# A change to a kernel

A Trainium2 kernel in raw Bass. Each change is traced through the code before it is run; then its result is given, and at the end why.

## The inputs

From the reference program:

~~~python
kernel_name = 'mk_adaln_ffn_d1_seqx_r2_c54201'
_drawn_inputs = setup_inputs
def setup_inputs(seed: int=0):
    np.random.seed(seed)
    _w = jnp.asarray
    def _rec_inputs():
        import jax
        import jax.numpy as jnp
        _rk = jax.random.key(seed)
        x = -0.000125 + 0.9999 * jax.random.normal(jax.random.fold_in(_rk, 1), (8, 512, 1024), jnp.float32)
        _lenS = 512 - jax.random.randint(jax.random.fold_in(_rk, 7), (8,), 0, max(1, 512 // 4) + 1, jnp.int32)
        _lenS2 = 512 - jax.random.randint(jax.random.fold_in(_rk, 8), (8,), 0, max(1, 512 // 4) + 1, jnp.int32)
        cond_2048 = 0.000782532 + 0.100527 * jax.random.normal(jax.random.fold_in(_rk, 11), (8, 1024), jnp.float32)
        return (x, cond_2048)
    x, cond_2048 = _rec_inputs()
    def _L0_cond_setup():
        import jax, jax.numpy as jnp
        import numpy as np
        key = jax.random.key(seed)
        k1, k2, k3 = jax.random.split(key, 3)
        B, L, D, K = (4, 2048, 1024, 4)
        x = jax.random.normal(k1, (B, L, D), dtype=jnp.float32)
        w = jax.random.normal(k2, (K, 1, D), dtype=jnp.float32) * 0.1
        b = jax.random.normal(k3, (D,), dtype=jnp.float32) * 0.1
        return {'x': x, 'w': w, 'b': b}
    _L0_cond_all = _L0_cond_setup()
    _L0_cond_in = {k: v for k, v in _L0_cond_all.items() if k in ('b',)}
    del _L0_cond_all
    def _L0_ffn_setup():
        import jax, jax.numpy as jnp
        import numpy as np
        B, S, H, E = (2, 2048, 1024, 8)
        key = jax.random.key(seed)
        k1, k2, k3 = jax.random.split(key, 3)
        x = jax.random.normal(k1, (B, S, H), dtype=jnp.float32)
        w_router = jax.random.normal(k2, (E, H), dtype=jnp.float32) * (1.0 / np.sqrt(H))
        w_experts = jax.random.normal(k3, (E, H, H), dtype=jnp.float32) * (1.0 / np.sqrt(H))
        return {'x': x, 'w_router': w_router, 'w_experts': w_experts}
    _L0_ffn_all = _L0_ffn_setup()
    _L0_ffn_in = {k: v for k, v in _L0_ffn_all.items() if k in ('w_router', 'w_experts')}
    del _L0_ffn_all
    return {'x': x, 'cond_2048': cond_2048, 'L0_cond_b': _L0_cond_in['b'], 'L0_ffn_w_router': _L0_ffn_in['w_router'], 'L0_ffn_w_experts': _L0_ffn_in['w_experts']}
def setup_inputs(seed=0):
    import zlib
    import numpy as np
    out = dict(_drawn_inputs(seed))
    spreads = {}
    factors = {}
    for name, (base, spread) in spreads.items():
        noise = np.random.default_rng([zlib.crc32(name.encode()), seed]).standard_normal(out[name].shape)
        drawn = base * np.exp(spread * noise) if base else spread * noise
        out[name] = jnp.asarray(drawn.astype(out[name].dtype))
    for name, factor in factors.items():
        out[name] = (out[name] * factor).astype(out[name].dtype)
    return out
~~~

## The kernel

This version passes the check below. Lines that stand in the diff are not repeated here, as marked.

~~~python
from contextlib import ExitStack
import numpy as np
import concourse.bass as bass
from concourse import mybir
ALU = mybir.AluOpType
# ... lines 6 to 11 stand in the diff
P = 128
BATCH, SEQ, H, TAPS, EXPERTS = 8, 512, 1024, 8, 8
# ... lines 14 to 31 stand in the diff
C_TILE = C_SLOT + SLOTS
C_ROW = C_TILE + TILES
C_SPLIT = C_ROW + 1
N_CONST = C_SPLIT + TILES
def shape_constants():
    c = np.zeros((P, N_CONST), np.float32)
    c[:, C_IDENT:C_IDENT + P] = np.eye(P)
    c[:, C_BEFORE:C_BEFORE + P] = np.triu(np.ones((P, P)), 1)
    c[:, C_ONES:C_ONES + P] = 1.0
    c[:, C_IOTA:C_IOTA + P] = np.arange(P)
    c[:, C_FIRST:C_FIRST + EXPERTS] = EXPERTS - np.arange(EXPERTS)
    c[:, C_SLOT:C_SLOT + SLOTS] = np.arange(SLOTS)
    c[:, C_TILE:C_TILE + TILES] = np.arange(TILES) + 1
    c[:, C_ROW] = np.arange(P)
# ... lines 46 to 62 stand in the diff
        def sb(name, shape, dt=F32):
            return ctx.enter_context(nc.sbuf_tensor(name, shape, dt))
# ... lines 65 to 81 stand in the diff
        chosen = sb("chosen", [P, TILES, EXPERTS])
        scan = sb("scan", [P, 2, TILES, EXPERTS])
        small = sb("small", [P, 6, EXPERTS])
        many = sb("many", [P, EXPERTS, TILES])
        pos = sb("pos", [P, TILES])
        pos_i = sb("pos_i", [P, 3, TILES], I32)
# ... lines 88 to 116 stand in the diff
        turned = sem("turned")
        turn_copied = sem("turn_copied")
        logit_done = sem("logit_done")
        y_out = [sem(f"y_out{n}") for n in range(2)]
        route_step = sem("route_step")
        chosen_ready = sem("chosen_ready")
        ranked = sem("ranked")
        hot_ready = sem("hot_ready")
# ... lines 125 to 215 stand in the diff
                for k in range(RING):
# ... lines 217 to 241 stand in the diff
                ins.then_inc(route_step, 1)
                dve.wait_ge(route_step, steps[0])
            def per_token(a):
# ... lines 245 to 251 stand in the diff
            step(nc.vector.tensor_tensor(pick[:, :, :], pick[:, :, :], per_tile(cst[:, C_FIRST:C_FIRST + EXPERTS]), ALU.mult))
            step(nc.vector.tensor_reduce(top[:, :], pick[:, :, :], AX.X, ALU.max))
            step(nc.vector.tensor_scalar(top[:, :], top[:, :], 1.0, None, ALU.max))
            nc.vector.tensor_tensor(chosen[:, :, :], per_token(top[:, :]), per_tile(cst[:, C_FIRST:C_FIRST + EXPERTS]),
# ... lines 256 to 263 stand in the diff
                step(nc.vector.tensor_tensor(scan[:, 1 - src, d:], scan[:, src, d:], scan[:, src, :TILES - d], ALU.add))
                src, d = 1 - src, 2 * d
            count = scan[:, src, TILES - 1]
# ... lines 267 to 286 stand in the diff
            step(nc.vector.tensor_reduce(pos[:, :], pick[:, :, :], AX.X, ALU.add))
            step(nc.vector.tensor_copy(pos_i[:, 0, :], pos[:, :]))
            step(nc.vector.tensor_scalar(pos_i[:, 1, :], pos_i[:, 0, :], P - 1, None, ALU.bitwise_and))
            step(nc.vector.tensor_scalar(pos_i[:, 2, :], pos_i[:, 0, :], 7, None, ALU.logical_shift_right))
            step(nc.vector.tensor_tensor(row_hot, pos_i[:, 1, :].unsqueeze(2).to_broadcast([P, TILES, P]),
                                         cst[:, C_IOTA:C_IOTA + P].unsqueeze(1).to_broadcast([P, TILES, P]), ALU.is_equal))
            step(nc.vector.tensor_tensor(slot_eq, pos_i[:, 2, :].unsqueeze(2).to_broadcast([P, TILES, SLOTS]),
                                         cst[:, C_SLOT:C_SLOT + SLOTS].unsqueeze(1).to_broadcast([P, TILES, SLOTS]),
                                         ALU.is_equal))
            nc.vector.tensor_scalar(slot_hot[:, :, 0:SLOTS], slot_eq, cst[:, C_ROW:C_ROW + 1], None, ALU.mult
                                    ).then_inc(hot_ready, 1)
# ... lines 298 to 308 stand in the diff
            step(nc.vector.scalar_tensor_tensor(out=ids[:, 3, :], in0=ids[:, 1, :], scalar=float(P), in1=ids[:, 0, :],
# ... lines 310 to 367 stand in the diff
                mm = nc.tensor.matmul(ids_ps, row_hot[:, t, :], slot_hot[:, t, :], start=(t == 0), stop=(t == TILES - 1))
# ... lines 369 to 398 stand in the diff
                gemm(0, k, True)
            with pe.Fori(1, ROUNDS - 1) as i:
                for k in range(RING):
                    turn(i + (k + 1) // RING, (k + 1) % RING, False)
                    gemm(i, k, False)
            for k in range(RING):
                if k + 1 < RING:
                    turn(ROUNDS - 1, k + 1, False)
                gemm(ROUNDS - 1, k, False)
        @block.gpsimd
# ... lines 409 to 422 stand in the diff
                at = bass.IndirectOffsetOnAxis(ap=idx[:, k:k + 1].bitcast(U32), axis=0)
                nc.gpsimd.indirect_dma_start(y_row[:, k, :], None, y_dram, at, bounds_check=last_token,
                                             oob_is_err=False).then_inc(y_got[k], 16)
                nc.gpsimd.indirect_dma_start(x_row[:, k, :], None, x_rows, at, bounds_check=last_token,
                                             oob_is_err=False).then_inc(x_got[k], 16)
            def scatter(i, k):
                pool.wait_ge(res_done, i * RING + k + 1)
                pool.sem_inc(scatter_issued, 1)
                at = bass.IndirectOffsetOnAxis(ap=idx[:, k:k + 1].bitcast(U32), axis=0)
# ... lines 432 to 444 stand in the diff
                scatter(i - 1, 1)
                gather(i, 1, False)
                scatter(i - 1, 2)
                gather(i, 2, False)
                scatter(i, 0)
            scatter(ROUNDS - 1, 1)
            scatter(ROUNDS - 1, 2)
            for k in range(RING):
                pool.wait_ge(row_out[k], 16 * ROUNDS)
def kernel(x, cond_2048, L0_cond_b, L0_ffn_w_router, L0_ffn_w_experts):
    import numpy as _np
    import concourse.bacc as _bacc
    from concourse import mybir as _mybir
# ... lines 458 to 464 stand in the diff
        "router": _np.asarray(L0_ffn_w_router).reshape(EXPERTS, HC, P).transpose(2, 1, 0),
        "experts": _np.asarray(L0_ffn_w_experts).reshape(EXPERTS, H, HC, P).transpose(0, 3, 2, 1),
        "consts": shape_constants(),
    }
    arrays = {k: _np.ascontiguousarray(v) for k, v in arrays.items()}
    nc = _bacc.Bacc("TRN2", target_bir_lowering=False, num_devices=1)
    args = [nc.dram_tensor(k, v.shape, _mybir.dt.from_np(v.dtype), kind="ExternalInput").ap() for k, v in arrays.items()]
    out = nc.dram_tensor("out", (TOKENS, H), _mybir.dt.float32, kind="ExternalOutput").ap()
    build(nc, *args, out)
    r = _run(nc, [arrays], core_ids=[0])
    return r.results[0]["out"].reshape(BATCH, SEQ, H)
~~~

## The check

Each version is built for the chip and then run in the instruction-level simulator with its race detector on. The run must end, and the outputs must be finite and agree with the reference within bounds. A version can fail by a data race, a semaphore race, a deadlock, NaN or inf, wrong values, a read of memory that it has not written, or a refusal by the build. The simulator fills memory that was never written with NaN and refuses most reads of bytes that still belong to an earlier tile.

## Change 1, to the kernel above

~~~diff
--- before.py
+++ after.py
@@ -6,6 +6,7 @@
 ACT = mybir.ActivationFunctionType
 AX = mybir.AxisListType
 F32 = mybir.dt.float32
+F32R = mybir.dt.float32r
 BF16 = mybir.dt.bfloat16
 I32 = mybir.dt.int32
 U32 = mybir.dt.uint32
@@ -14,18 +15,27 @@
 TOKENS = BATCH * SEQ
 HC = H // P
 TILES = TOKENS // P
-TPB = SEQ // P
 PAD = TAPS - 1
 HALF = 512
+GROUP = 2
+GROUPS = BATCH // GROUP
+TPG = GROUP * SEQ // P
 SLOTS = (TOKENS + EXPERTS * (P - 1)) // P
 RING = 3
 ROUNDS = SLOTS // RING
 assert ROUNDS * RING == SLOTS
+HI, LO = 0, 1
 WBUFS = 2
-PE_TAPS = [list(range(3 if c % 2 == 0 else 2)) for c in range(HC)]
-DVE_TAPS = [[k for k in range(TAPS) if k not in PE_TAPS[c]] for c in range(HC)]
-N_DIAG = max(len(t) for t in PE_TAPS)
-CONV_BANKS = 3
+RAW = 4
+W_SIZE = 2 * HC * H
+PE_COUNT = [4, 0, 0, 4, 4, 0, 2, 4]
+PE_TAPS = [list(range(n)) for n in PE_COUNT]
+ACT_TAP = TAPS - 1
+DVE_TAPS = [[k for k in range(TAPS) if k >= n and (n or k != ACT_TAP)] for n in PE_COUNT]
+PE_CHUNKS = [c for c in range(HC) if PE_COUNT[c]]
+N_PE = len(PE_CHUNKS)
+DIAG = {ck: n for n, ck in enumerate((c, k) for c in range(HC) for k in PE_TAPS[c])}
+LAG = 4
 C_IDENT, C_BEFORE, C_ONES, C_IOTA = 0, P, 2 * P, 3 * P
 C_FIRST = 4 * P
 C_SLOT = C_FIRST + EXPERTS
@@ -46,17 +56,18 @@
     c[:, C_SPLIT:C_SPLIT + TILES] = P * np.arange(TILES)
     return c
 def dve_schedule():
+    lanes = [[(c, k) for c in range(n, HC, 2) for k in DVE_TAPS[c]] for n in range(2)]
     order, last, done = [], {}, {}
-    for c in range(0, HC, 2):
-        for n in range(max(len(DVE_TAPS[c]), len(DVE_TAPS[c + 1]))):
-            for cc in (c, c + 1):
-                if n < len(DVE_TAPS[cc]):
-                    order.append((cc, DVE_TAPS[cc][n], last.get(cc)))
-                    last[cc] = len(order) - 1
-                    done[cc] = len(order)
+    for n in range(max(map(len, lanes))):
+        for lane in lanes:
+            if n < len(lane):
+                c, k = lane[n]
+                order.append((c, k, last.get(c)))
+                last[c] = len(order) - 1
+                done[c] = len(order)
     return order, done
 DVE_ORDER, DVE_DONE = dve_schedule()
-DVE_PER_BATCH = len(DVE_ORDER)
+DVE_PER_GROUP = len(DVE_ORDER)
 def build(nc, x_t, x_rows, conv_w, conv_b, router, experts, consts, out):
     ctx = ExitStack()
     with ctx:
@@ -65,17 +76,26 @@
         def sem(name):
             return ctx.enter_context(nc.semaphore(name))
         y_dram = nc.dram_tensor("y_dram", [TOKENS, H], F32, kind="Internal").ap()
+        x_size, y_size = HC * GROUP * (PAD + SEQ), HC * GROUP * SEQ
+        w_at = -(-nc.sbuf_base // 32) * 32
+        w_all = sb("w_all", [P, max(WBUFS * W_SIZE, (WBUFS - 1) * W_SIZE + x_size + y_size)], F32R)
+        assert nc.sbuf_base >= w_at + 4 * WBUFS * W_SIZE
+        conv_at = w_at + 4 * (WBUFS - 1) * W_SIZE
+        x_sb = nc.alloc_sbuf_tensor_at("x_sb", [P, HC, GROUP, PAD + SEQ], F32, offset=conv_at)
+        y_t = nc.alloc_sbuf_tensor_at("y_t", [P, HC, GROUP, SEQ], F32, offset=conv_at + 4 * x_size)
+        w_raw = sb("w_raw", [P, RAW, H])
+        rows = sb("rows", [P, 2 * RING, H])
+        y_row, x_row = rows[:, 0:RING, :], rows[:, RING:2 * RING, :]
+        stage = [rows[:, 2 * n:2 * n + 2, :].rearrange("p a n -> p (a n)").rearrange("p (j n) -> p j n", j=TPG)
+                 for n in range(2)]
+        ys_at = -(-nc.sbuf_base // 32) * 32
+        ys = sb("ys", [P, 2, RING, HC, P], F32R)
+        assert len(DIAG) * P <= 2 * RING * HC * P and nc.sbuf_base >= ys_at + 4 * 2 * RING * HC * P
+        diag = nc.alloc_sbuf_tensor_at("diag", [P, len(DIAG), P], F32, offset=ys_at)
         cst = sb("cst", [P, N_CONST])
         taps = sb("taps", [P, HC, TAPS])
         bias = sb("bias", [P, HC])
         wr = sb("wr", [P, HC, EXPERTS])
-        diag = sb("diag", [P, HC, N_DIAG, P])
-        x_sb = sb("x_sb", [P, 2, HC, PAD + SEQ])
-        y_t = sb("y_t", [P, 2, HC, SEQ])
-        y_row = sb("y_row", [P, RING, H])
-        x_row = sb("x_row", [P, RING, H])
-        ys_t = sb("ys_t", [P, RING, HC, P])
-        w_sb = sb("w_sb", [P, WBUFS, HC, H])
         logits = sb("logits", [P, TILES, EXPERTS])
         top = sb("top", [P, TILES])
         pick = sb("pick", [P, TILES, EXPERTS])
@@ -88,29 +108,31 @@
         slot_cmp = sb("slot_cmp", [P, SLOTS, EXPERTS])
         slot_f = sb("slot_f", [P, SLOTS])
         slot_expert = sb("slot_expert", [P, SLOTS], I32)
-        slot_end = sb("slot_end", [P, EXPERTS], I32)
+        slot_first = sb("slot_first", [P, SLOTS], I32)
         ids = sb("ids", [P, 4, SLOTS])
         ids_i = sb("ids_i", [P, SLOTS], I32)
         idx = sb("idx", [P, RING], I32)
+        w_sb = w_all[:, 0:WBUFS * W_SIZE]
         ident = cst[:, C_IDENT:C_IDENT + P]
-        x_flat = x_sb[:, :, :, :].rearrange("p a c s -> p (a c s)")
+        x_flat = x_sb[:, :, :, :].rearrange("p c b s -> p (c b s)")
         nA, nB = TILES * P // 2, TILES * SLOTS
         row_hot = x_flat[:, 0:nA].bitcast(BF16).rearrange("p (t r) -> p t r", t=TILES)
         slot_hot = x_flat[:, nA:nA + nB].bitcast(BF16).rearrange("p (t s) -> p t s", t=TILES)
         slot_eq = x_flat[:, nA + nB:nA + 2 * nB].rearrange("p (t s) -> p t s", t=TILES)
         ps = ctx.enter_context(nc.psum_tensor("ps", [P, 8, HALF], F32))
-        conv_ps = [ps[:, n, :] for n in range(CONV_BANKS)]
-        logit_ps = ps[:, 3, 0:TILES * EXPERTS].rearrange("p (t e) -> p t e", t=TILES)
-        rank_ps = ps[:, 4, 0:TILES * EXPERTS].rearrange("p (t e) -> p t e", t=TILES)
-        total_ps = ps[:, 5, 0:TILES * EXPERTS].rearrange("p (t e) -> p t e", t=TILES)
-        ids_ps = ps[:, 3, 0:2 * SLOTS]
+        conv_ps = [ps[:, 2 * n:2 * n + 2, :] for n in range(2)]
+        logit_ps = ps[:, 4, 0:TILES * EXPERTS].rearrange("p (t e) -> p t e", t=TILES)
+        rank_ps = ps[:, 0, 0:TILES * EXPERTS].rearrange("p (t e) -> p t e", t=TILES)
+        total_ps = ps[:, 1, 0:TILES * EXPERTS].rearrange("p (t e) -> p t e", t=TILES)
+        ids_ps = ps[:, 2, 0:2 * SLOTS]
         turn_ps = [ps[:, 6 + h, :] for h in range(2)]
+        turn_both = ps[:, 6:8, :].rearrange("p a n -> p (a n)")
         out_ps = [ps[:, 2 * k:2 * k + 2, :].rearrange("p a n -> p (a n)") for k in range(RING)]
         const_in = sem("const_in")
         diag_ready = sem("diag_ready")
         pads_zero = sem("pads_zero")
         rows_zero = sem("rows_zero")
-        x_in = [sem(f"x_in{n}") for n in range(2)]
+        x_in = [sem(f"x_in{c}") for c in range(HC)]
         conv_mm = sem("conv_mm")
         conv_seed = sem("conv_seed")
         taps_done = sem("taps_done")
@@ -125,91 +147,113 @@
         ids_done = sem("ids_done")
         slots_ready = sem("slots_ready")
         ids_ready = sem("ids_ready")
-        w_in = [sem(f"w_in{n}") for n in range(WBUFS)]
-        w_ready = sem("w_ready")
+        raw_in = [sem(f"raw_in{n}") for n in range(RAW)]
+        w_hi = sem("w_hi")
+        w_split = sem("w_split")
         idx_ready = sem("idx_ready")
         gather_issued = sem("gather_issued")
         scatter_issued = sem("scatter_issued")
         y_got = [sem(f"y_got{n}") for n in range(RING)]
         x_got = [sem(f"x_got{n}") for n in range(RING)]
         ys_turned = sem("ys_turned")
-        ys_ready = sem("ys_ready")
+        ys_hi = sem("ys_hi")
+        ys_lo = sem("ys_lo")
         gemm_done = sem("gemm_done")
         res_done = sem("res_done")
         row_out = [sem(f"row_out{n}") for n in range(RING)]
         block = ctx.enter_context(nc.Block())
-        PAIRS = BATCH // 2
+        def pe_units(g, c):
+            return g * N_PE + sum(m <= c for m in PE_CHUNKS)
         @block.sync
         def _(sp):
-            for dst, src in ((cst[:, :], consts), (taps[:, :, :], conv_w), (bias[:, :], conv_b),
-                             (wr[:, :, :], router)):
+            def load_x(g, c):
+                src = x_t[g, c] if isinstance(g, int) else x_t[bass.ds(g, 1), c].rearrange("g p b s -> (g p) b s")
+                sp.dma_start(x_sb[:, c, :, PAD:], src).then_inc(x_in[c], 16)
+            def load_raw(e, c, first):
+                if not first:
+                    sp.wait_ge(w_split, e * HC + (c + 1 - RAW))
+                src = (experts[e, :, c, :] if isinstance(e, int)
+                       else experts[bass.ds(e, 1), :, c, :].rearrange("e p f -> (e p) f"))
+                sp.dma_start(w_raw[:, c % RAW, :], src).then_inc(raw_in[c % RAW], 16)
+            def store_y(g, m):
+                sp.wait_ge(turn_copied, (g * HC + 2 * m + 2) * 2)
+                sp.dma_start(y_dram[bass.ds(g * (TPG * P), TPG * P), 2 * m * P:(2 * m + 2) * P]
+                             .rearrange("(j p) n -> p j n", p=P), stage[m % 2]).then_inc(y_out[m % 2], 16)
+            for dst, src in ((cst[:, :], consts), (taps[:, :, :], conv_w)):
                 sp.dma_start(dst, src).then_inc(const_in, 16)
-            def load_x(b, n):
-                sp.dma_start(x_sb[:, n, :, PAD:], x_t[bass.ds(b, 1)].rearrange("b p c s -> (b p) c s")
-                             if not isinstance(b, int) else x_t[b]).then_inc(x_in[n], 16)
-            def store_y(b, n):
-                for j in range(TPB):
-                    sp.wait_ge(turn_copied, (b * TPB + j + 1) * 2)
-                    sp.dma_start(y_dram[bass.ds((b * TPB + j) * P, P), :], y_row[:, j % 2, :]).then_inc(y_out[j % 2], 16)
             load_x(0, 0)
-            load_x(1, 1)
-            for e in range(WBUFS):
-                sp.dma_start(w_sb[:, e], experts[e]).then_inc(w_in[e], 16)
-            with sp.Fori(0, PAIRS - 1) as i:
-                for n in range(2):
-                    sp.wait_ge(taps_done, (i * 2 + n + 1) * DVE_PER_BATCH)
-                    load_x(i * 2 + n + 2, n)
-                    store_y(i * 2 + n, n)
-            for n in range(2):
-                store_y(BATCH - 2 + n, n)
-            for e in range(WBUFS):
-                sp.wait_ge(w_in[e], 16)
-                sp.sem_inc(w_ready, 1)
-            sp.wait_ge(slots_ready, 1)
-            with sp.Fori(1, EXPERTS // WBUFS) as i:
-                for n in range(WBUFS):
-                    end = sp.value_load(slot_end[0:1, bass.ds(i * WBUFS + n - WBUFS, 1)], min_val=0, max_val=SLOTS)
-                    sp.wait_ge(gemm_done, end)
-                    sp.dma_start(w_sb[:, n], experts[bass.ds(i * WBUFS + n, 1)].rearrange("e p c f -> (e p) c f")
-                                 ).then_inc(w_in[n], 16)
-                    sp.wait_ge(w_in[n], (i + 1) * 16)
-                    sp.sem_inc(w_ready, 1)
+            for dst, src in ((bias[:, :], conv_b), (wr[:, :, :], router)):
+                sp.dma_start(dst, src).then_inc(const_in, 16)
+            for c in range(1, HC):
+                load_x(0, c)
+            for c in range(RAW):
+                load_raw(0, c, True)
+            with sp.Fori(0, GROUPS - 1) as g:
+                for c in range(HC):
+                    sp.wait_ge(taps_done, g * DVE_PER_GROUP + DVE_DONE[c])
+                    load_x(g + 1, c)
+                    if c % 2 == 1 and c > 2:
+                        store_y(g, (c - 3) // 2)
+                store_y(g, HC // 2 - 1)
+            for m in range(HC // 2):
+                store_y(GROUPS - 1, m)
+            for c in range(RAW, HC):
+                load_raw(0, c, False)
+            with sp.Fori(1, EXPERTS) as e:
+                for c in range(HC):
+                    load_raw(e, c, False)
         @block.scalar
         def _(act):
             act.wait_ge(const_in, 64)
-            def batch(b, n, first):
+            act.wait_ge(pads_zero, 1)
+            def seed(g, c, first):
+                if not first:
+                    act.wait_ge(logit_done, (g - 1) * HC + c + 1)
+                if PE_COUNT[c]:
+                    act.wait_ge(conv_mm, pe_units(g, c))
+                    nc.scalar.activation(y_t[:, c, :, :], conv_ps[PE_CHUNKS.index(c) % 2], ACT.Identity,
+                                         bias=bias[:, c:c + 1]).then_inc(conv_seed, 1)
+                else:
+                    act.wait_ge(x_in[c], (g + 1) * 16)
+                    nc.scalar.activation(y_t[:, c, :, :], x_sb[:, c, :, ACT_TAP:ACT_TAP + SEQ], ACT.Identity,
+                                         bias=bias[:, c:c + 1], scale=taps[:, c, ACT_TAP:ACT_TAP + 1]).then_inc(conv_seed, 1)
+            def copy_out(g, c, first):
+                for h in range(2):
+                    act.wait_ge(turned, (g * HC + c) * 2 + h + 1)
+                    if c % 2 == 0 and h == 0 and not (first and c < 4):
+                        act.wait_ge(y_out[c // 2 % 2], g * 32 + c // 4 * 16)
+                    nc.scalar.copy(stage[c // 2 % 2][:, 4 * h:4 * h + 4, c % 2 * P:(c % 2 + 1) * P],
+                                   turn_ps[h].rearrange("p (j n) -> p j n", j=TPG // 2)).then_inc(turn_copied, 1)
+            for c in range(HC):
+                seed(0, c, True)
+                if c >= LAG:
+                    copy_out(0, c - LAG, True)
+            with act.Fori(1, GROUPS) as g:
                 for c in range(HC):
-                    act.wait_ge(conv_mm, b * HC + c + 1)
-                    if not first:
-                        act.wait_ge(logit_done, (b - 1) * TPB)
-                    nc.scalar.activation(y_t[:, n, c, :], conv_ps[c % CONV_BANKS] if isinstance(b, int) else
-                                         conv_bank(b, c), ACT.Identity, bias=bias[:, c:c + 1]).then_inc(conv_seed, 1)
-            def conv_bank(b, c):
-                return conv_ps[c % CONV_BANKS]
-            def rows(b, n, first):
-                for j in range(TPB):
-                    for h in range(2):
-                        act.wait_ge(turned, (b * TPB + j) * 2 + h + 1)
-                        if h == 0 and not (first and j < 2):
-                            act.wait_ge(y_out[j % 2], ((b * TPB + j) // 2) * 16 if isinstance(b, int)
-                                        else b * (TPB // 2 * 16) + (j // 2) * 16)
-                        nc.scalar.copy(y_row[:, j % 2, h * HALF:(h + 1) * HALF], turn_ps[h]).then_inc(turn_copied, 1)
-            batch(0, 0, True)
-            batch(1, 1, True)
-            rows(0, 0, True)
-            with act.Fori(1, PAIRS) as i:
-                batch(i * 2, 0, False)
-                rows(i * 2 - 1, 1, False)
-                batch(i * 2 + 1, 1, False)
-                rows(i * 2, 0, False)
-            rows(BATCH - 1, 1, False)
+                    seed(g, c, False)
+                    copy_out(g - (c < LAG), (c - LAG) % HC, False)
+            for c in range(LAG, HC):
+                copy_out(GROUPS - 1, c, False)
+            def high(e, buf, c):
+                act.wait_ge(raw_in[c % RAW], (e * (HC // RAW) + (c // RAW + 1)) * 16)
+                nc.scalar.copy(w_sb[:, bass.ds(buf * W_SIZE + c * H, H)], w_raw[:, c % RAW, :]).then_inc(w_hi, 1)
+            for c in range(HC):
+                high(0, 0, c)
+            act.wait_ge(slots_ready, 1)
+            act.wait_ge(ids_ready, 1)
             def slot(i, k, first):
-                for h in range(2):
-                    act.wait_ge(ys_turned, (i * RING + k) * 2 + h + 1)
-                    if not first:
-                        act.wait_ge(gemm_done, i * RING + (k + 1 - RING))
-                    nc.scalar.copy(ys_t[:, k, 4 * h:4 * h + 4, :].rearrange("p c s -> p (c s)"), turn_ps[h]
-                                   ).then_inc(ys_ready, 1)
+                t = i * RING + k
+                act.wait_ge(ys_turned, t + 1)
+                if not first:
+                    act.wait_ge(gemm_done, i * RING + (k + 1 - RING))
+                nc.scalar.copy(ys[:, HI, k, :, :].rearrange("p c s -> p (c s)"), turn_both).then_inc(ys_hi, 1)
+                new = act.value_load(slot_first[0:1, bass.ds(t, 1)], min_val=0, max_val=1)
+                with act.If(new == 1):
+                    e = act.value_load(slot_expert[0:1, bass.ds(t, 1)], min_val=0, max_val=EXPERTS - 2)
+                    if not (first and k == 0):
+                        act.wait_ge(gemm_done, t)
+                    for c in range(HC):
+                        high(e + 1, (e + 1) % WBUFS, c)
             for k in range(RING):
                 slot(0, k, True)
             with act.Fori(1, ROUNDS) as i:
@@ -217,25 +261,27 @@
                     slot(i, k, False)
         @block.vector
         def _(dve):
-            for n in range(2):
-                nc.vector.memset(x_sb[:, n, :, 0:PAD], 0.0).then_inc(pads_zero, 1)
-            nc.vector.memset(y_row[:, 2, :], 0.0).then_inc(rows_zero, 1)
-            nc.vector.memset(x_row[:, :, :], 0.0).then_inc(rows_zero, 1)
+            nc.vector.memset(x_sb[:, :, :, 0:PAD], 0.0).then_inc(pads_zero, 1)
+            nc.vector.memset(rows[:, 4:2 * RING, :], 0.0).then_inc(rows_zero, 1)
             dve.wait_ge(const_in, 64)
-            dve.wait_ge(pads_zero, 2)
-            def batch(b, n, half):
-                dve.wait_ge(x_in[n], (half + 1) * 16)
-                for m, (c, k, before) in enumerate(DVE_ORDER):
+            dve.wait_ge(pads_zero, 1)
+            with dve.Fori(0, GROUPS) as g:
+                for c, k, before in DVE_ORDER:
                     if before is None:
-                        dve.wait_ge(conv_seed, b * HC + c + 1)
+                        dve.wait_ge(x_in[c], (g + 1) * 16)
+                        dve.wait_ge(conv_seed, g * HC + c + 1)
                     else:
-                        dve.wait_ge(taps_done, b * DVE_PER_BATCH + before + 1)
-                    y = y_t[:, n, c, :]
-                    nc.vector.scalar_tensor_tensor(out=y, in0=x_sb[:, n, c, k:k + SEQ], scalar=taps[:, c, k:k + 1],
+                        dve.wait_ge(taps_done, g * DVE_PER_GROUP + before + 1)
+                    y = y_t[:, c, :, :]
+                    nc.vector.scalar_tensor_tensor(out=y, in0=x_sb[:, c, :, k:k + SEQ], scalar=taps[:, c, k:k + 1],
                                                    in1=y, op0=ALU.mult, op1=ALU.add).then_inc(taps_done, 1)
-            with dve.Fori(0, PAIRS) as i:
-                for n in range(2):
-                    batch(i * 2 + n, n, i)
+            def low(e, buf, c):
+                dve.wait_ge(w_hi, e * HC + c + 1)
+                nc.vector.tensor_tensor(w_sb[:, bass.ds(buf * W_SIZE + (HC + c) * H, H)], w_raw[:, c % RAW, :],
+                                        w_sb[:, bass.ds(buf * W_SIZE + c * H, H)].bitcast(F32), ALU.subtract
+                                        ).then_inc(w_split, 1)
+            for c in range(HC):
+                low(0, 0, c)
             steps = [0]
             def step(ins):
                 steps[0] += 1
@@ -245,7 +291,7 @@
                 return a.unsqueeze(2).to_broadcast([P, TILES, EXPERTS])
             def per_tile(a):
                 return a.unsqueeze(1).to_broadcast([P, TILES, EXPERTS])
-            dve.wait_ge(logit_done, TILES)
+            dve.wait_ge(logit_done, GROUPS * HC)
             step(nc.vector.tensor_copy(logits[:, :, :], logit_ps))
             step(nc.vector.tensor_reduce(top[:, :], logits[:, :, :], AX.X, ALU.max))
             step(nc.vector.tensor_tensor(pick[:, :, :], logits[:, :, :], per_token(top[:, :]), ALU.is_equal))
@@ -256,8 +302,7 @@
                                     ALU.is_equal).then_inc(chosen_ready, 1)
             dve.wait_ge(ranked, 1)
             step(nc.vector.tensor_copy(scan[:, 0], total_ps))
-            src = 0
-            d = 1
+            src, d = 0, 1
             while d < TILES:
                 nc.vector.tensor_copy(scan[:, 1 - src, 0:d], scan[:, src, 0:d]).then_inc(route_step, 1)
                 steps[0] += 1
@@ -267,20 +312,18 @@
             step(nc.vector.tensor_tensor(many[:, :, :], count.unsqueeze(2).to_broadcast([P, EXPERTS, TILES]),
                                          cst[:, C_SPLIT:C_SPLIT + TILES].unsqueeze(1).to_broadcast([P, EXPERTS, TILES]),
                                          ALU.is_gt))
-            step(nc.vector.tensor_reduce(small[:, 0, :], many[:, :, :], AX.X, ALU.add))
-            step(nc.vector.tensor_scalar(small[:, 0, :], small[:, 0, :], 1.0, None, ALU.max))
+            step(nc.vector.tensor_reduce(small[:, 2, :], many[:, :, :], AX.X, ALU.add))
+            step(nc.vector.tensor_scalar(small[:, 2, :], small[:, 2, :], 1.0, None, ALU.max))
+            step(nc.vector.tensor_copy(small[:, 0, :], small[:, 2, :]))
             ends, d = 0, 1
             while d < EXPERTS:
                 nc.vector.tensor_copy(small[:, 1 - ends, 0:d], small[:, ends, 0:d]).then_inc(route_step, 1)
                 steps[0] += 1
-                if d == 1:
-                    nc.vector.tensor_copy(small[:, 2, :], small[:, ends, :]).then_inc(route_step, 1)
-                    steps[0] += 1
                 step(nc.vector.tensor_tensor(small[:, 1 - ends, d:], small[:, ends, d:], small[:, ends, :EXPERTS - d], ALU.add))
                 ends, d = 1 - ends, 2 * d
-            end = small[:, ends, :]
-            step(nc.vector.tensor_tensor(small[:, 3, :], end, small[:, 2, :], ALU.subtract))
-            step(nc.vector.tensor_scalar(small[:, 4, :], small[:, 3, :], float(P), None, ALU.mult))
+            end, start = small[:, ends, :], small[:, 3, :]
+            step(nc.vector.tensor_tensor(start, end, small[:, 2, :], ALU.subtract))
+            step(nc.vector.tensor_scalar(small[:, 4, :], start, float(P), None, ALU.mult))
             step(nc.vector.tensor_tensor(pick[:, :, :], rank_ps, per_tile(small[:, 4, :]), ALU.add))
             step(nc.vector.tensor_tensor(pick[:, 1:, :], pick[:, 1:, :], scan[:, src, :TILES - 1], ALU.add))
             step(nc.vector.tensor_tensor(pick[:, :, :], pick[:, :, :], chosen[:, :, :], ALU.mult))
@@ -298,11 +341,17 @@
             nc.vector.tensor_tensor(slot_hot[:, :, SLOTS:], slot_eq,
                                     cst[:, C_TILE:C_TILE + TILES].unsqueeze(2).to_broadcast([P, TILES, SLOTS]),
                                     ALU.mult).then_inc(hot_ready, 1)
-            step(nc.vector.tensor_tensor(slot_cmp[:, :, :], cst[:, C_SLOT:C_SLOT + SLOTS].unsqueeze(2).to_broadcast([P, SLOTS, EXPERTS]),
-                                         end.unsqueeze(1).to_broadcast([P, SLOTS, EXPERTS]), ALU.is_ge))
+            def per_slot(a, n):
+                return a.unsqueeze(1).to_broadcast([P, SLOTS, n])
+            def slots(n):
+                return cst[:, C_SLOT:C_SLOT + SLOTS].unsqueeze(2).to_broadcast([P, SLOTS, n])
+            step(nc.vector.tensor_tensor(slot_cmp[:, :, :], slots(EXPERTS), per_slot(end, EXPERTS), ALU.is_ge))
             step(nc.vector.tensor_reduce(slot_f[:, :], slot_cmp[:, :, :], AX.X, ALU.add))
             step(nc.vector.tensor_scalar(slot_expert[:, :], slot_f[:, :], float(EXPERTS - 1), None, ALU.min))
-            nc.vector.tensor_copy(slot_end[:, :], end).then_inc(slots_ready, 1)
+            step(nc.vector.tensor_tensor(slot_cmp[:, :, 0:EXPERTS - 1], slots(EXPERTS - 1),
+                                         per_slot(start[:, 0:EXPERTS - 1], EXPERTS - 1), ALU.is_equal))
+            step(nc.vector.tensor_reduce(slot_f[:, :], slot_cmp[:, :, 0:EXPERTS - 1], AX.X, ALU.add))
+            nc.vector.tensor_copy(slot_first[:, :], slot_f[:, :]).then_inc(slots_ready, 1)
             dve.wait_ge(ids_done, 1)
             step(nc.vector.tensor_copy(ids[:, 0:2, :].rearrange("p a s -> p (a s)"), ids_ps))
             step(nc.vector.tensor_scalar(ids[:, 2, :], ids[:, 1, :], 0.5, float(2 * TOKENS), ALU.is_lt, ALU.mult))
@@ -310,58 +359,77 @@
                                                 op0=ALU.mult, op1=ALU.add))
             nc.vector.scalar_tensor_tensor(out=ids_i[:, :], in0=ids[:, 3, :], scalar=float(-P), in1=ids[:, 2, :],
                                            op0=ALU.add, op1=ALU.add).then_inc(ids_ready, 1)
-            def slot(i, k):
+            dve.wait_ge(slots_ready, 1)
+            def residual(i, k):
                 dve.wait_ge(gemm_done, i * RING + k + 1)
                 dve.wait_ge(x_got[k], (i + 1) * 16)
                 nc.vector.tensor_tensor(x_row[:, k, :], out_ps[k], x_row[:, k, :], ALU.add).then_inc(res_done, 1)
-            with dve.Fori(0, ROUNDS) as i:
+            def slot(i, k, first):
+                t = i * RING + k
+                dve.wait_ge(ys_hi, t + 1)
+                nc.vector.tensor_tensor(ys[:, LO, k, :, :].rearrange("p c s -> p (c s)"), turn_both,
+                                        ys[:, HI, k, :, :].rearrange("p c s -> p (c s)").bitcast(F32), ALU.subtract
+                                        ).then_inc(ys_lo, 1)
+                if not (first and k == 0):
+                    residual(i if k else i - 1, (k - 1) % RING)
+                new = dve.value_load(slot_first[0:1, bass.ds(t, 1)], min_val=0, max_val=1)
+                with dve.If(new == 1):
+                    e = dve.value_load(slot_expert[0:1, bass.ds(t, 1)], min_val=0, max_val=EXPERTS - 2)
+                    for c in range(HC):
+                        low(e + 1, (e + 1) % WBUFS, c)
+            for k in range(RING):
+                slot(0, k, True)
+            with dve.Fori(1, ROUNDS) as i:
                 for k in range(RING):
-                    slot(i, k)
+                    slot(i, k, False)
+            residual(ROUNDS - 1, RING - 1)
         @block.tensor
         def _(pe):
             pe.wait_ge(const_in, 64)
-            pe.wait_ge(diag_ready, sum(len(t) for t in PE_TAPS))
-            pe.wait_ge(pads_zero, 2)
-            def conv(b, n, half, first):
-                pe.wait_ge(x_in[n], (half + 1) * 16)
+            pe.wait_ge(diag_ready, len(DIAG))
+            pe.wait_ge(pads_zero, 1)
+            def conv(g, c, first):
+                n = PE_CHUNKS.index(c)
+                pe.wait_ge(x_in[c], (g + 1) * 16)
+                if not (first and n < 2):
+                    back = PE_CHUNKS[n - 2 if n >= 2 else N_PE - 1 - (N_PE - 1 - n) % 2]
+                    pe.wait_ge(conv_seed, (g if n >= 2 else g - 1) * HC + back + 1)
+                for b in range(GROUP):
+                    for k in PE_TAPS[c]:
+                        mm = nc.tensor.matmul(conv_ps[n % 2][:, b, :], diag[:, DIAG[c, k], :], x_sb[:, c, b, k:k + SEQ],
+                                              start=(k == PE_TAPS[c][0]), stop=(k == PE_TAPS[c][-1]))
+                mm.then_inc(conv_mm, 1)
+            def post(g, c, first):
+                pe.wait_ge(taps_done, g * DVE_PER_GROUP + DVE_DONE[c])
+                y = y_t[:, c, :, :].rearrange("p b s -> p (b s)")
+                for h in range(2):
+                    if not (first and c == 0):
+                        pe.wait_ge(turn_copied, (g * HC + c) * 2 + h - 1)
+                    for q in range(TPG // 2):
+                        j = h * (TPG // 2) + q
+                        tr = nc.tensor.transpose(turn_ps[h][:, q * P:(q + 1) * P], y[:, j * P:(j + 1) * P], ident)
+                    tr.then_inc(turned, 1)
+                for j in range(TPG):
+                    mm = nc.tensor.matmul(ps[:, 4, bass.ds((g * TPG + j) * EXPERTS, EXPERTS)], y[:, j * P:(j + 1) * P],
+                                          wr[:, c, :], start=(c == 0 and j == 0), stop=(c == HC - 1 and j == TPG - 1),
+                                          skip_group_check=True)
+                mm.then_inc(logit_done, 1)
+            for c in range(HC):
+                if PE_COUNT[c]:
+                    conv(0, c, True)
+                if c >= LAG:
+                    post(0, c - LAG, True)
+            with pe.Fori(1, GROUPS) as g:
                 for c in range(HC):
-                    if not (first and c < CONV_BANKS):
-                        prev = c - CONV_BANKS if c >= CONV_BANKS else (c + HC - 1 - (HC - 1 - c) % CONV_BANKS) - HC
-                        back = max(m for m in range(HC) if m % CONV_BANKS == c % CONV_BANKS) - HC if c < CONV_BANKS else c - CONV_BANKS
-                        pe.wait_ge(conv_seed, b * HC + back + 1)
-                    for k in PE_TAPS[c]:
-                        mm = nc.tensor.matmul(conv_ps[c % CONV_BANKS], diag[:, c, k, :], x_sb[:, n, c, k:k + SEQ],
-                                              start=(k == PE_TAPS[c][0]), stop=(k == PE_TAPS[c][-1]))
-                    mm.then_inc(conv_mm, 1)
-            def post(b, n, first):
-                pe.wait_ge(taps_done, (b + 1) * DVE_PER_BATCH)
-                for j in range(TPB):
-                    cols = slice(j * P, (j + 1) * P)
-                    for h in range(2):
-                        if not (first and j == 0):
-                            pe.wait_ge(turn_copied, (b * TPB + j) * 2 + h - 1)
-                        for q in range(4):
-                            tr = nc.tensor.transpose(turn_ps[h][:, q * P:(q + 1) * P], y_t[:, n, 4 * h + q, cols], ident)
-                        tr.then_inc(turned, 1)
-                    for c in range(HC):
-                        mm = nc.tensor.matmul(logit_tile(b, j), y_t[:, n, c, cols], wr[:, c, :],
-                                              start=(c == 0), stop=(c == HC - 1))
-                    mm.then_inc(logit_done, 1)
-            def logit_tile(b, j):
-                return ps[:, 3, bass.ds((b * TPB + j) * EXPERTS, EXPERTS)]
-            conv(0, 0, 0, True)
-            conv(1, 1, 0, False)
-            post(0, 0, True)
-            with pe.Fori(1, PAIRS) as i:
-                conv(i * 2, 0, i, False)
-                post(i * 2 - 1, 1, False)
-                conv(i * 2 + 1, 1, i, False)
-                post(i * 2, 0, False)
-            post(BATCH - 1, 1, False)
+                    if PE_COUNT[c]:
+                        conv(g, c, False)
+                    post(g - (c < LAG), (c - LAG) % HC, False)
+            for c in range(LAG, HC):
+                post(GROUPS - 1, c, False)
             pe.wait_ge(chosen_ready, 1)
             hot = chosen[:, :, :].rearrange("p t e -> p (t e)")
-            nc.tensor.matmul(ps[:, 4, 0:TILES * EXPERTS], cst[:, C_BEFORE:C_BEFORE + P], hot, start=True, stop=True)
-            nc.tensor.matmul(ps[:, 5, 0:TILES * EXPERTS], cst[:, C_ONES:C_ONES + P], hot, start=True, stop=True
+            nc.tensor.matmul(ps[:, 0, 0:TILES * EXPERTS], cst[:, C_BEFORE:C_BEFORE + P], hot, start=True, stop=True)
+            nc.tensor.matmul(ps[:, 1, 0:TILES * EXPERTS], cst[:, C_ONES:C_ONES + P], hot, start=True, stop=True
                              ).then_inc(ranked, 1)
             pe.wait_ge(hot_ready, 2)
             for t in range(TILES):
@@ -369,30 +437,29 @@
             mm.then_inc(ids_done, 1)
             def turn(i, k, first):
                 pe.wait_ge(y_got[k], (i + 1) * 16)
-                for h in range(2):
-                    if not first:
-                        pe.wait_ge(ys_ready, (i * RING + k) * 2 + (h - 1))
-                    for q in range(4):
-                        c = 4 * h + q
-                        tr = nc.tensor.transpose(turn_ps[h][:, q * P:(q + 1) * P], y_row[:, k, c * P:(c + 1) * P], ident)
-                    tr.then_inc(ys_turned, 1)
+                if not first:
+                    pe.wait_ge(ys_lo, i * RING + k)
+                for c in range(HC):
+                    tr = nc.tensor.transpose(turn_ps[c // 4][:, c % 4 * P:(c % 4 + 1) * P],
+                                             y_row[:, k, c * P:(c + 1) * P], ident)
+                tr.then_inc(ys_turned, 1)
             def gemm(i, k, first):
-                e = pe.value_load(slot_expert[0:1, bass.ds(i * RING + k, 1)] if not isinstance(i, int)
-                                  else slot_expert[0:1, i * RING + k:i * RING + k + 1], min_val=0, max_val=EXPERTS - 1)
-                pe.wait_ge(ys_ready, (i * RING + k) * 2 + 2)
-                pe.wait_ge(w_ready, e + 1)
+                e = pe.value_load(slot_expert[0:1, bass.ds(i * RING + k, 1)], min_val=0, max_val=EXPERTS - 1)
+                pe.wait_ge(ys_lo, i * RING + k + 1)
+                pe.wait_ge(w_split, (e + 1) * HC)
                 if not first:
                     pe.wait_ge(res_done, i * RING + (k + 1 - RING))
-                buf = e % WBUFS
-                w_flat = w_sb[:, :, :, :].rearrange("p b c f -> p (b c f)")
+                at = (e % WBUFS) * W_SIZE
                 for c in range(HC):
-                    for f in range(2):
-                        mm = nc.tensor.matmul(out_ps[k][:, f * HALF:(f + 1) * HALF], ys_t[:, k, c, :],
-                                              w_flat[:, bass.ds(buf * (HC * H) + (c * H + f * HALF), HALF)],
-                                              start=(c == 0), stop=(c == HC - 1))
+                    for a, b in ((HI, HI), (HI, LO), (LO, HI)):
+                        for f in range(2):
+                            mm = nc.tensor.matmul(out_ps[k][:, f * HALF:(f + 1) * HALF], ys[:, a, k, c, :],
+                                                  w_sb[:, bass.ds(at + ((b * HC + c) * H + f * HALF), HALF)],
+                                                  start=(c == 0 and (a, b) == (HI, HI)),
+                                                  stop=(c == HC - 1 and (a, b) == (LO, HI)))
                 mm.then_inc(gemm_done, 1)
             pe.wait_ge(slots_ready, 1)
-            pe.wait_ge(rows_zero, 2)
+            pe.wait_ge(rows_zero, 1)
             turn(0, 0, True)
             for k in range(RING):
                 turn((k + 1) // RING, (k + 1) % RING, False)
@@ -409,14 +476,12 @@
         def _(pool):
             last_token = pool.alloc_register("last_token")
             pool.wait_ge(const_in, 64)
-            for c in range(HC):
-                for k in PE_TAPS[c]:
-                    nc.gpsimd.tensor_scalar(diag[:, c, k, :], ident, taps[:, c, k:k + 1], None, ALU.mult
-                                            ).then_inc(diag_ready, 1)
+            for (c, k), n in DIAG.items():
+                nc.gpsimd.tensor_scalar(diag[:, n, :], ident, taps[:, c, k:k + 1], None, ALU.mult).then_inc(diag_ready, 1)
             def gather(i, k, first):
                 if not first:
                     pool.wait_ge(row_out[k], i * 16)
-                    pool.wait_ge(ys_turned, (i * RING + k) * 2 + (2 - 2 * RING))
+                    pool.wait_ge(ys_turned, i * RING + (k + 1 - RING))
                 nc.gpsimd.tensor_copy(idx[:, k:k + 1], ids_i[:, bass.ds(i * RING + k, 1)]).then_inc(idx_ready, 1)
                 pool.wait_ge(idx_ready, i * RING + k + 1)
                 pool.sem_inc(gather_issued, 1)
@@ -432,13 +497,12 @@
                 nc.gpsimd.indirect_dma_start(out, at, x_row[:, k, :], None, bounds_check=last_token,
                                              oob_is_err=False).then_inc(row_out[k], 16)
             pool.reg_mov(last_token, TOKENS - 1)
-            pool.wait_ge(y_out[0], 16 * TILES // 2)
-            pool.wait_ge(y_out[1], 16 * TILES // 2)
-            pool.wait_ge(rows_zero, 2)
+            for n in range(2):
+                pool.wait_ge(y_out[n], 16 * GROUPS * HC // 4)
+            pool.wait_ge(rows_zero, 1)
             pool.wait_ge(ids_ready, 1)
-            gather(0, 0, True)
-            gather(0, 1, True)
-            gather(0, 2, True)
+            for k in range(RING):
+                gather(0, k, True)
             scatter(0, 0)
             with pool.Fori(1, ROUNDS) as i:
                 gather(i, 0, False)
@@ -458,7 +522,7 @@
     from concourse.bass_utils import run_bass_kernel_spmd as _run
     x = _np.asarray(x)
     arrays = {
-        "x_t": x.reshape(BATCH, SEQ, HC, P).transpose(0, 3, 2, 1),
+        "x_t": x.reshape(GROUPS, GROUP, SEQ, HC, P).transpose(0, 3, 4, 1, 2),
         "x_rows": x.reshape(TOKENS, H),
         "conv_w": _np.asarray(cond_2048).reshape(TAPS, HC, P).transpose(2, 1, 0),
         "conv_b": _np.asarray(L0_cond_b).reshape(HC, P).transpose(1, 0),
~~~

### Trace

1. Hunks in order.
 - Constants: GROUP=2, GROUPS=4, TPG=8, RAW=4, W_SIZE=16384, PE_COUNT sum 18, LAG=4.
 - `dve_schedule`: two lanes over all chunks.
 - Buffers: F32R `w_all`, with `x_sb`/`y_t` laid over weight buffer 1. `w_raw` is new. `rows` holds `stage`, `y_row` and `x_row`. `ys` holds HI/LO, with `diag` laid over it. `slot_first` replaces `slot_end`.
 - PSUM: conv 0-3, logits 4, rank 0, total 1, ids 2, turn 6-7, out 0-5.
 - Semaphores: `x_in` per chunk, `raw_in`, `w_hi`, `w_split`, `ys_hi`, `ys_lo`.
 - Sync, ACT, DVE, PE and Pool programs are rewritten; host `x_t` becomes [G,HC,P,2,SEQ].

2. Space. `x_size`=8·2·519=8304 and `y_size`=8192, so `w_all` has max(32768, 32880)=32880 words=131520 B. `w_raw` 16384, `rows` 24576 and `ys` 24576 give 197056. The small ones, with N_CONST=624: cst 2496, taps 256, bias 32, wr 256, logits 1024, top 128, pick 1024, chosen 1024, scan 2048, small 192, many 1024, pos 128, pos_i 384, slot_cmp 1248, slot_f/slot_expert/slot_first 468, ids 624, ids_i 156, idx 12: 12524. The total is 209580 B, about 209.6 KB with padding, against 212992. It fits if the base starts at or near zero. `y_t` ends at word 16384+16496=32880, inside `w_all`; `diag` needs 2304 of 6144 words.

3. DVE schedule. Even lane: c0 4 taps, c2 7, c4 4, c6 6 =21. Odd: 7,4,7,4 =22. Total 43. DVE_DONE = 7,14,21,22,29,36,41,43 for c0..c7. Chunks with PE_COUNT 0 get tap 7 from ACT and taps 0-6 from DVE; the others split with no tap lost. Each tap after a chunk's first waits `before + 1`, so the in-place `y` is ordered.

4. Does `load_x(g+1,c)` overwrite live x? It waits `taps_done` for the last DVE tap of c, whose first tap waited `conv_seed`, which follows either `conv_mm` or ACT's own x read. All three readers are covered.

5. Conv banks. PE_CHUNKS=[0,3,4,6,7], slot n%2. For g=1, n=0: back index 4-(4%2)=4, chunk 7, the last user of slot 0, wait 8. For n=1: 4-(3%2)=3, chunk 6, slot 1, wait 7. For n=4: chunk 4. All name the true previous user. `pe_units(g,c)` counts g·5 plus position, matching one `conv_mm` per conv.

6. Can the LAG pipeline deadlock? In group 1, `seed(1,0)` needs `logit_done` 1, long past, and `conv(1,0)`, which PE issues before `post(0,4)`. `conv(1,0)` needs `seed(0,7)`, placed on ACT before `copy_out(0,3)`. `seed(g,5)` follows `copy_out(g,0)`, needing only tap 7 of the schedule, while c5 first appears near position 24. `seed(g,7)` follows `copy_out(g,2)`, needing tap 21, before c7 starts at n=18. No cycle. On sync, `store_y(g,3)` waits for `copy_out(g,7)`, in ACT's next group after seeds (g+1,0..3); their x loads precede it.

7. Stages. Each is 2048 words as [8,256]. `copy_out` for c=4 waits `y_out[0]` at g·32+16, the store of m=0; c=0 of the next group waits both stores. No store shares its semaphore with one in flight. Pool waits 16·4·8//4=128 on each, equal to 8 stores. PE waits `turn_copied` 2(8g+c)-1 before half 0 and one more before half 1, so each turn bank has been read.

8. Logits in bank 4. `start=(c == 0 and j == 0)` clears the bank's bits once per group. PE finishes `post(g-1,7)` at c=3, before `post(g,0)` at c=4, so no open sum is cut. For j=1..7 at c=0 the bits are clear, so these overwrite; later chunks add. Old groups keep their data, since the Trainium skill's PSUM page says only bits are cleared.

9. Routing. `small[2]` keeps the clamped counts and `small[0]` is copied before the scan; three doublings leave `ends`=1; `start` = end minus count in row 3. `slot_first` is 1 at starts of experts 0..6 only, matching `max_val=EXPERTS - 2`. rank/total banks 0-1 are written after `chosen_ready`, when all seeds have read the conv banks.

10. Does weight buffer 1 overwrite live `row_hot`, `slot_hot`, `slot_eq` or `y_t`? ACT waits `slots_ready` and `ids_ready`; the latter follows `ids_done`, hence the last PE read. DVE's `low` waits `w_hi`. Closed. `high(0,0,c)` goes to words 0-8191 of buffer 0, clear of `x_sb`, which starts at word 16384. `ys` over `diag` is written after `ys_turned`, past every conv.

11. Raw ring. `load_raw(0,4)` waits `w_split` 1; `load_raw(e,0)` waits 8e-3, chunk 4 of e-1, the same ring slot. `w_split` counts DVE `low`, which waited for ACT's `high`, so both readers are done. `raw_in[0]` for e=1,c=4 needs (2+2)·16=64, four loads. ACT and DVE alternate through ring reuse without a circular wait.

12. Weight swap. At the first slot t of expert e, `gemm_done >= t` ends all expert e-1 gemms, the last users of buffer (e+1)%2. `gemm(t-1)` needs `ys_lo` t and its own weights, loaded earlier. At t=0 buffer 1 has had no gemm. Expert 7 is loaded at expert 6's start: final `w_split` is 64, as `(e+1)*HC` asks.

13. Delayed residual. `residual(t-1)` comes after LO(t), so it needs gather t. Pool's `scatter(i-1,2)` needs residual 3i-1, which needs `gather(i,0)`, issued earlier; `scatter(i,0)` needs `gather(i,1)`, also earlier. `turn(t)` waits `ys_lo` t, after both readers of banks 6-7; ACT and DVE reads are serialised by `ys_hi`. `gemm` waits `res_done` t-2 before reusing its pair. The last residual is explicit.

14. Uninitialised rows: rows 0-3 are filled by stages (all 8×256 columns), rows 4-5 by memset. Skipped gather rows therefore stay finite. `y_got` follows `y_out`, so turn banks and stage rows are free.

15. Operands. DVE subtracts with one PSUM and one SBUF input. Both gemm operands are F32R, written as F32R by ACT and DVE; HI·HI+HI·LO+LO·HI keeps most of the fp32 product. `start` is set once per output bank. The Trainium skill does not say how float32r rounds, nor whether the placed allocation or engine `If` is accepted; nothing printed refutes them.

16. No fault was established. The riskiest access is ACT and DVE writing weight buffer 1 over the convolution storage; `act.wait_ge(ids_ready, 1)` with `dve.wait_ge(w_hi, e * HC + c + 1)` closes it. The residual risk is a builder refusal or the narrow space. The forecast is a pass.

Verdict before the run: it passes the check (chance of passing: 80 in 100).

### Result

The version passed the check.

## Why change 1 passed

A near version failed with a data race:

~~~text
PsumBankConflict: PSUM bank conflict (core 0): PE WRITE(ps) and the earlier Activation READ(ps) both use PSUM bank 0, partitions 0-31, and nothing orders them: the earlier instruction is Activation instruction #14 and engine PE is only synchronized with Activation instructions through #13.
Prior Instruction I-308 : ACT Activation wait:S[conv_mm]>=5 out=[dt.float32@y_t_50_set+7168:[[8192, 128], [1, 1024]]] in=[dt.float32@ps_set:[[4096, 128], [1, 1024]], dt.float32@bias_set+7:[[8, 128], [1, 1]], 1, 0] func=ActivationFunctionType.Identity  update:S[conv_seed]++1
[cut]
~~~

From that version to this one:

~~~diff
--- before.py
+++ after.py
@@ -393,5 +393,5 @@
                 pe.wait_ge(x_in[c], (g + 1) * 16)
                 if not (first and n < 2):
-                    back = PE_CHUNKS[n - 2]
+                    back = PE_CHUNKS[n - 2 if n >= 2 else N_PE - 1 - (N_PE - 1 - n) % 2]
                     pe.wait_ge(conv_seed, (g if n >= 2 else g - 1) * HC + back + 1)
                 for b in range(GROUP):
~~~

The tightest place is the reuse of the two conv bank pairs across groups. There are five PE chunks, `PE_CHUNKS` = [0, 3, 4, 6, 7], and `conv_ps[n % 2]` makes chunk 7 (n=4) the last user of banks 0-1 and chunk 6 (n=3) the last of banks 2-3. `conv(1, 0)` writes bank 0 again, so it must wait for the seed of chunk 7. The printed expression gives index 4-(4%2)=4, chunk 7, and `conv_seed` >= 8.

The near version used `PE_CHUNKS[n - 2]`; at n=0 this is index -2, chunk 6, and the wait is only 7. Its message shows that pair: the Activation read writes `y_t` at +7168 = 7·1024, chunk 7, after `conv_mm` >= 5, and PE writes bank 0. In the ACT program `seed(0, 7)` is instruction #14. PE's knowledge ends at #13, the second copy of chunk 2, through `turn_copied` >= 6 in `post(0, 3)`. At n=1 the near version waited for chunk 7, which was more than enough.

The rule is that a bank's next writer must be ordered after its last reader on another engine. It comes from the message, and the Trainium skill's page on PSUM says the same per bank and quadrant. The code's line meets it.

The trace in hindsight. The forecast was right. Step 5 decided it: it computed index 4 and chunk 7 with wait 8 for n=0, index 3 and chunk 6 with wait 7 for n=1, exactly the line on which the near version differs. The byte total of 209580, the schedule's 43 taps and the semaphore counts recount the same. Steps 2 and 15 left open the start of free SBUF, the placed allocations, the engine `If` and float32r rounding; the pass settles these for the build and the simulator's bounds only. The chip was not run.

To carry over. When a ring of PSUM banks is carried across a loop whose number of users is not a multiple of the ring size, compute for each first user which one last held its bank. A negative index such as `n - 2` names the wrong one when the count is odd and the ring is two.
